# Reordering attention and FFN hand-offs in a hand-synchronised macaron block: per-row release of the down projection, earlier transposes of the first two probability tiles, an earlier V product for the second batch, and later bias additions

A Trainium2 kernel in raw Bass, reviewed for correctness before it was run.

## The reference

~~~python
import numpy as np
import jax
import jax.numpy as jnp
def _softmax(x, axis=-1):
    return jax.nn.softmax(x, axis=axis)
def _gelu(x):
    return jax.nn.gelu(x, approximate=True)
def _silu(x):
    return jax.nn.silu(x)
def _sigmoid(x):
    return jax.nn.sigmoid(x)
def _layernorm(x, axis=-1, eps=1e-05):
    m = jnp.mean(x, axis=axis, keepdims=True)
    v = jnp.var(x, axis=axis, keepdims=True)
    return (x - m) / jnp.sqrt(v + eps)
def _scatter_add(tgt, idx, src, axis=0):
    return tgt.at[idx].add(src)
def _segment_sum(src, seg, n):
    return jax.ops.segment_sum(src, seg, n)
kernel_name = 'mk_macaron_d1_jaxref_r8_f7350b'
def setup_inputs(seed: int=0):
    np.random.seed(seed)
    _w = jnp.asarray
    def _L0_attn_setup():
        import jax, jax.numpy as jnp
        import numpy as np
        H = 512
        D = H // 4
        key = jax.random.key(seed)
        k1, k2, k3, k4, k5 = jax.random.split(key, 5)
        x = jax.random.normal(k1, (4, 512, H), dtype=jnp.float32)
        s_in = 1.0 / np.sqrt(H)
        Wqkv = jax.random.normal(k2, (H, 3 * D), dtype=jnp.float32) * s_in
        bqkv = jax.random.normal(k3, (3 * D,), dtype=jnp.float32) * 0.01
        Wo = jax.random.normal(k4, (D, H), dtype=jnp.float32) * (1.0 / np.sqrt(D))
        bo = jax.random.normal(k5, (H,), dtype=jnp.float32) * 0.01
        return {'x': x, 'Wqkv': Wqkv, 'bqkv': bqkv, 'Wo': Wo, 'bo': bo}
    _L0_attn_in = _L0_attn_setup()
    def _L0_ffn_setup():
        import jax, jax.numpy as jnp
        import numpy as np
        HID = 512
        INTER = 1376
        BITS = 4
        PACK = 8
        MAXQ = 15
        GROUP = 128
        def _dequant(qweight, scales, qzeros, g_idx):
            shifts = jnp.arange(PACK, dtype=jnp.uint32) * BITS
            qw = qweight.astype(jnp.uint32)
            w = (qw[:, None, :] >> shifts[None, :, None] & MAXQ).reshape(-1, qweight.shape[1])
            qz = qzeros.astype(jnp.uint32)
            z = ((qz[:, :, None] >> shifts[None, None, :] & MAXQ) + 1).reshape(qzeros.shape[0], -1)
            s = scales[g_idx]
            return (w.astype(scales.dtype) - z[g_idx].astype(scales.dtype)) * s
        key = jax.random.key(seed)
        ks = jax.random.split(key, 16)
        def qw(k, K, N):
            return jax.random.randint(k, (K // PACK, N), 0, 2147483647, dtype=jnp.int32)
        def qz(k, G, N):
            return jax.random.randint(k, (G, N // PACK), 0, 2147483647, dtype=jnp.int32)
        def sc(k, G, N):
            return jax.random.uniform(k, (G, N), jnp.float32, 0.001, 0.01)
        Gk = HID // GROUP
        Gd = INTER // GROUP
        return {'x': jax.random.normal(ks[0], (4, 256, HID), jnp.float32), 'gate_qweight': qw(ks[1], HID, INTER), 'gate_scales': sc(ks[2], Gk, INTER), 'gate_qzeros': qz(ks[3], Gk, INTER), 'gate_g_idx': (jnp.arange(HID) // GROUP).astype(jnp.int32), 'up_qweight': qw(ks[4], HID, INTER), 'up_scales': sc(ks[5], Gk, INTER), 'up_qzeros': qz(ks[6], Gk, INTER), 'up_g_idx': (jnp.arange(HID) // GROUP).astype(jnp.int32), 'down_qweight': qw(ks[7], INTER, HID), 'down_scales': sc(ks[8], Gd, HID), 'down_qzeros': qz(ks[9], Gd, HID), 'down_g_idx': (jnp.arange(INTER) // GROUP).astype(jnp.int32)}
    _L0_ffn_in = _L0_ffn_setup()
    _d = {'L0_attn_x': _L0_attn_in['x'], 'L0_attn_Wqkv': _L0_attn_in['Wqkv'], 'L0_attn_bqkv': _L0_attn_in['bqkv'], 'L0_attn_Wo': _L0_attn_in['Wo'], 'L0_attn_bo': _L0_attn_in['bo'], 'L0_ffn_gate_qweight': _L0_ffn_in['gate_qweight'], 'L0_ffn_gate_scales': _L0_ffn_in['gate_scales'], 'L0_ffn_gate_qzeros': _L0_ffn_in['gate_qzeros'], 'L0_ffn_gate_g_idx': _L0_ffn_in['gate_g_idx'], 'L0_ffn_up_qweight': _L0_ffn_in['up_qweight'], 'L0_ffn_up_scales': _L0_ffn_in['up_scales'], 'L0_ffn_up_qzeros': _L0_ffn_in['up_qzeros'], 'L0_ffn_up_g_idx': _L0_ffn_in['up_g_idx'], 'L0_ffn_down_qweight': _L0_ffn_in['down_qweight'], 'L0_ffn_down_scales': _L0_ffn_in['down_scales'], 'L0_ffn_down_qzeros': _L0_ffn_in['down_qzeros'], 'L0_ffn_down_g_idx': _L0_ffn_in['down_g_idx']}
    _x0 = _d['L0_attn_x']
    _d['L0_attn_x'] = jax.random.normal(jax.random.fold_in(jax.random.key(seed), 1), (2, 1024, 512), dtype=_x0.dtype)
    del _x0
    return _d
def reference(L0_attn_x, L0_attn_Wqkv, L0_attn_bqkv, L0_attn_Wo, L0_attn_bo, L0_ffn_gate_qweight, L0_ffn_gate_scales, L0_ffn_gate_qzeros, L0_ffn_gate_g_idx, L0_ffn_up_qweight, L0_ffn_up_scales, L0_ffn_up_qzeros, L0_ffn_up_g_idx, L0_ffn_down_qweight, L0_ffn_down_scales, L0_ffn_down_qzeros, L0_ffn_down_g_idx):
    def _L0_attn_ref(x, Wqkv, bqkv, Wo, bo):
        import jax, jax.numpy as jnp
        import numpy as np
        H = 512
        D = H // 4
        B, S, C = x.shape
        d = C // 4
        qkv = jnp.einsum('bsc,cf->bsf', x, Wqkv) + bqkv
        qkv = qkv.reshape(B, S, 3, d)
        q, k, v = (qkv[:, :, 0], qkv[:, :, 1], qkv[:, :, 2])
        scale = 1.0 / jnp.sqrt(jnp.float32(d)).astype(x.dtype)
        attn = jnp.einsum('bqd,bkd->bqk', q, k) * scale
        attn = jax.nn.softmax(attn, axis=-1)
        out = jnp.einsum('bqk,bkd->bqd', attn, v)
        return jnp.einsum('bqd,dc->bqc', out, Wo) + bo
    def _L0_ffn_ref(x, gate_qweight, gate_scales, gate_qzeros, gate_g_idx, up_qweight, up_scales, up_qzeros, up_g_idx, down_qweight, down_scales, down_qzeros, down_g_idx):
        import jax, jax.numpy as jnp
        import numpy as np
        HID = 512
        INTER = 1376
        BITS = 4
        PACK = 8
        MAXQ = 15
        GROUP = 128
        def _dequant(qweight, scales, qzeros, g_idx):
            shifts = jnp.arange(PACK, dtype=jnp.uint32) * BITS
            qw = qweight.astype(jnp.uint32)
            w = (qw[:, None, :] >> shifts[None, :, None] & MAXQ).reshape(-1, qweight.shape[1])
            qz = qzeros.astype(jnp.uint32)
            z = ((qz[:, :, None] >> shifts[None, None, :] & MAXQ) + 1).reshape(qzeros.shape[0], -1)
            s = scales[g_idx]
            return (w.astype(scales.dtype) - z[g_idx].astype(scales.dtype)) * s
        Wg = _dequant(gate_qweight, gate_scales, gate_qzeros, gate_g_idx)
        Wu = _dequant(up_qweight, up_scales, up_qzeros, up_g_idx)
        Wd = _dequant(down_qweight, down_scales, down_qzeros, down_g_idx)
        xf = x.reshape(-1, x.shape[-1])
        h = jax.nn.silu(xf @ Wg) * (xf @ Wu)
        out = h @ Wd
        return out.reshape(x.shape[:-1] + (Wd.shape[1],))
    x = L0_attn_x
    x = x + 0.5 * _L0_ffn_ref(_layernorm(x, axis=-1), L0_ffn_gate_qweight, L0_ffn_gate_scales, L0_ffn_gate_qzeros, L0_ffn_gate_g_idx, L0_ffn_up_qweight, L0_ffn_up_scales, L0_ffn_up_qzeros, L0_ffn_up_g_idx, L0_ffn_down_qweight, L0_ffn_down_scales, L0_ffn_down_qzeros, L0_ffn_down_g_idx)
    x = x + _L0_attn_ref(_layernorm(x, axis=-1), L0_attn_Wqkv, L0_attn_bqkv, L0_attn_Wo, L0_attn_bo)
    x = x + 0.5 * _L0_ffn_ref(_layernorm(x, axis=-1), L0_ffn_gate_qweight, L0_ffn_gate_scales, L0_ffn_gate_qzeros, L0_ffn_gate_g_idx, L0_ffn_up_qweight, L0_ffn_up_scales, L0_ffn_up_qzeros, L0_ffn_up_g_idx, L0_ffn_down_qweight, L0_ffn_down_scales, L0_ffn_down_qzeros, L0_ffn_down_g_idx)
    return x
_drawn_inputs = setup_inputs
def setup_inputs(seed=0):
    import zlib
    import numpy as np
    out = dict(_drawn_inputs(seed))
    spreads = {}
    factors = {'L0_attn_bqkv': 6.9, 'L0_attn_bo': 7.613}
    for name, (base, spread) in spreads.items():
        noise = np.random.default_rng([zlib.crc32(name.encode()), seed]).standard_normal(out[name].shape)
        drawn = base * np.exp(spread * noise) if base else spread * noise
        out[name] = jnp.asarray(drawn.astype(out[name].dtype))
    for name, factor in factors.items():
        out[name] = (out[name] * factor).astype(out[name].dtype)
    return out
~~~

## The kernel before

This version passed the check below.

Parts that the change does not touch are left out, as marked.

~~~python
from contextlib import ExitStack
import numpy as np
import concourse.bass as bass
from concourse import mybir
F32 = mybir.dt.float32
F32R = mybir.dt.float32r
BF16 = mybir.dt.bfloat16
I32 = mybir.dt.int32
ALU = mybir.AluOpType
ACT = mybir.ActivationFunctionType
AX_X = mybir.AxisListType.X
P = 128
TOKENS, HID, INTER = 2048, 512, 1376
PACK, BITS, GROUP = 8, 4, 128
ROWS = 512
ROUNDS = TOKENS // ROWS
RT = ROWS // P
KT = HID // P
NT = -(-INTER // P)
GK, GD = HID // GROUP, INTER // GROUP
HEAD = HID // 4
SEQ = 1024
QT = SEQ // P
EPS = 1e-5
SCALE = float(np.float32(1.0) / np.sqrt(np.float32(HEAD)))
PASSES = ((0, 0), (0, 1), (1, 0))
UNITS = 3 * NT
QSLOTS = 6
ITEM_QKV = UNITS
ITEM_O = UNITS + KT
ITEM_FFN = (0, UNITS + KT + 1)
Z_ROW = 32
FOLD = 64
D_TILES = 6
D_COLS = D_TILES * P
D_FROM = INTER - D_COLS
def width(i):
    return min(P, INTER - i * P)
def macaron(nc, x, w_qkv, b_qkv, w_o, b_o, packed, scales, zeros, g_idx, ident, shifts, groups, out):
    ctx = ExitStack()
    with ctx:
# ... lines 42 to 48 left out
        wgu_at = at[0]
        wgu = place("wgu", [P, NT, 2, 2, KT, P], F32R)
        wd_at = at[0]
        wd = place("wd", [P, NT, 2, HID], F32R)
        xT = place("xT", [P, 2, KT, ROWS], F32R)
        xn = place("xn", [P, RT, HID], F32)
# ... lines 55 to 83 left out
        SC = GK * INTER // P
        ZP = 16
        ZC = GK * INTER // PACK // ZP
        SP_D, SC_D = 8 * GD, HID // 8
        ZP_D, ZC_D = 4 * GD, HID // PACK // 4
# ... lines 89 to 120 left out
        rinv = place_over("rinv", [P, QT], F32)
        assert over[0] <= wd_at + NT * 2 * HID * 4
        def x_rows(t):
            return xn_odd if isinstance(t, int) and t in (5, 7) else xn
        def x_turned(t):
            return xT_odd if isinstance(t, int) and t in (5, 7) else xT
        XN_LOADS = {6: 5, 7: 2, 8: 6}
        ps = ctx.enter_context(nc.psum_tensor("ps", [P, 8, 512], F32))
        TURN_BANK = (2, 3, 0, 1)
        Z_BANK, S_BANK, DOWN_BANK = 2, 3, 4
        def pair_of(dequant, i):
            return i % 2 if not dequant else 0 if i else 2
        def turn_bank(t, k):
            return 4 + k if isinstance(t, int) and t == 0 else TURN_BANK[k]
        PT_BANK, PV_BANK, OUT_BANK = 2, 0, 1
        Q_BANK, K_BANK, V_BANK, VT_BANK = (5, 1), (6, 4), (4, 0), (7, 0)
        QKV_ORDER = ((2, 0, 1), (1, 2, 0))
        stream = nc.dram_tensor("stream", [2 * TOKENS, HID], F32, kind="Internal").ap()
        def sem(name):
            return ctx.enter_context(nc.semaphore(name))
        d_small, d_grp, d_cut_gu, d_cut_d, d_idx_gu, d_idx_d, d_xn, d_xn_odd, d_bqkv, d_wo, d_bo = (
            sem(n) for n in ("d_small", "d_grp", "d_cut_gu", "d_cut_d", "d_idx_gu", "d_idx_d", "d_xn", "d_xn_odd", "d_bqkv", "d_wo", "d_bo"))
        d_q = [sem(f"d_q{n}") for n in range(QSLOTS)]
        d_tab = [sem(f"d_tab{n}") for n in range(4)]
        d_wf = [sem(f"d_wf{n}") for n in range(2)]
        d_x0 = [sem(f"d_x0{n}") for n in range(RT)]
        d_res = [sem(f"d_res{n}") for n in range(RT)]
        d_st = [sem(f"d_st{n}") for n in range(RT)]
        s_gate, s_up, s_down, s_turn, s_sz = (sem(n) for n in ("s_gate", "s_up", "s_down", "s_turn", "s_sz"))
        s_qkv, s_vturn, s_score, s_pturn, s_pv, s_proj = (
            sem(n) for n in ("s_qkv", "s_vturn", "s_score", "s_pturn", "s_pv", "s_proj"))
        s_silu, s_hhi, s_xhi, s_whi, s_qkvhi, s_exp, s_phi, s_ohi, s_out = (
            sem(n) for n in ("s_silu", "s_hhi", "s_xhi", "s_whi", "s_qkvhi", "s_exp", "s_phi", "s_ohi", "s_out"))
        s_h, s_hlo, s_xlo, s_sum, s_bn, s_var, s_ln, s_int, s_unp, s_wf, s_tab, s_oh = (
            sem(n) for n in ("s_h", "s_hlo", "s_xlo", "s_sum", "s_bn", "s_var", "s_ln", "s_int", "s_unp", "s_wf", "s_tab", "s_oh"))
        s_qkvlo, s_max, s_nmx, s_plo, s_olo, s_rinv, s_last = (
            sem(n) for n in ("s_qkvlo", "s_max", "s_nmx", "s_plo", "s_olo", "s_rinv", "s_last"))
        s_cst, s_cut, s_ohd, s_rstd, s_wlo, s_xb, s_att = (
            sem(n) for n in ("s_cst", "s_cut", "s_ohd", "s_rstd", "s_wlo", "s_xb", "s_att"))
        def by_dve(b, j):
            return b == 1 and j >= QT - 2
        def out_bank(b, j):
            return DOWN_BANK + 2 + j % 2 if by_dve(b, j) else OUT_BANK
        def f32(ap):
            return ap.bitcast(F32)
        def unit(u):
            return u % 3, u // 3
        def unit_view(u, flat):
            m, i = unit(u)
            if m == 2:
                return flat[0:width(i), :]
            return flat.rearrange("p (k c) -> p k c", k=KT)[:, :, 0:width(i)]
# ... lines 173 to 208 left out
        CUT_STEPS, ZERO_STEPS = 5, PACK + 1
# ... lines 210 to 226 left out
        GU_COLS, DOWN_COLS = slice(0, HID), slice(HID, HID + D_COLS)
        block = ctx.enter_context(nc.Block())
        @block.sync
        def _(sp):
            def load_round(dram, first, t):
                odd = x_rows(t) is xn_odd
                sp.wait_ge(s_turn, KT * (t - (1 if odd or t in (6, 8) else 0)) if isinstance(t, int) else KT * t)
                sp.dma_start(x_rows(t)[:, :, :], row_tiles(dram, first)).then_inc(d_xn_odd if odd else d_xn, 16)
            def load_residual(dram, first, t, slots=range(RT)):
# ... lines 236 to 285 left out
            def ffn(phase):
# ... lines 287 to 309 left out
                if phase == 0:
                    for k in range(KT):
                        item = ITEM_QKV + k
                        sp.wait_ge(s_wlo, item - 1)
                        sp.dma_start(wf[:, item % 2, 0:3 * HEAD], w_qkv[k * P:(k + 1) * P, :]).then_inc(d_wf[item % 2], 16)
                    sp.wait_ge(s_up, NT * c + 4)
                    load_round(stream, ROWS, 5)
                    load_round(stream, 2 * ROWS, 6)
                    sp.wait_ge(s_up, NT * c + 6)
                    sp.wait_ge(s_wlo, ITEM_O - 1)
                    sp.dma_start(wf[:, ITEM_O % 2, :], w_o).then_inc(d_wo, 16)
# ... lines 321 to 352 left out
        def _(pe):
            def product(bank_ap, lhs, rhs, first, last):
                for n, (a, b) in enumerate(PASSES):
                    mm = pe.matmul(bank_ap, lhs(a), rhs(b), start=first and n == 0, stop=last and n == 2)
                return mm
            def turn(t, kts):
                for k in kts:
                    for r in range(RT):
                        mm = pe.transpose(ps[:, turn_bank(t, k), r * P:(r + 1) * P], x_rows(t)[:, r, k * P:(k + 1) * P],
                                          idt[:, :])
                    mm.then_inc(s_turn, 1)
            def gate_up(i, m, pair, kts=range(KT), by_tile=False):
                w = width(i)
                for k in kts:
                    if by_tile:
                        pe.wait_ge(s_xlo, k + 1)
                    mm = product(ps[0:w, 2 * pair + m, :], lambda h: wgu[:, i, h, m, k, 0:w], lambda h: xT[:, h, k, :],
                                 k == 0, k == KT - 1)
                if k == KT - 1:
                    mm.then_inc((s_gate, s_up)[m], 1)
            def down(i, n):
                w = width(i)
                pe.wait_ge(s_hlo, n + 1)
                for r in range(RT):
                    mm = product(ps[:, DOWN_BANK + r, :], lambda h: hT[0:w, i % 2, h, r * P:(r + 1) * P],
                                 lambda h: wd[0:w, i, h, :], i == 0, i == NT - 1)
                mm.then_inc(s_down, 1)
            def scales_zeros(phase, u):
                if u >= UNITS:
                    return
                m, i = unit(u)
                w = width(i)
                if u:
                    if phase == 0 and u in (2, 3 * D_TILES + 2):
                        if u == 2:
                            pe.wait_ge(s_oh, 4)
                        pe.wait_ge(d_tab[2 if u == 2 else 3], 64)
                    pe.wait_ge(s_wf, UNITS * phase + u)
                g = (GK, GK, GD)[m]
                row = FOLD if m == 1 or (m == 2 and i >= D_TILES) else 0
                for rows, bank in ((slice(row + Z_ROW, row + Z_ROW + g), Z_BANK), (slice(row, row + 3 * g), S_BANK)):
                    if m == 2:
                        col = i * P - (D_FROM if row else 0)
                        mm = pe.matmul(ps[0:w, bank, :], oh_d[rows, col:col + w], tab_d[rows, :], start=True, stop=True)
                    else:
                        for k in range(KT):
                            mm = pe.matmul(ps[:, bank, k * P:k * P + w], oh_gu[rows, k * P:(k + 1) * P],
                                           tab_gu[rows, i * P:i * P + w], start=True, stop=True)
                mm.then_inc(s_sz, 1)
            def ffn_round(phase, c, dequant, turn_next):
                f, t, item = 4 * phase + c, 8 * phase + c, ITEM_FFN[phase]
                if not dequant or phase:
                    pe.wait_ge(s_xlo, KT * (t + 1))
                for i in range(NT):
                    n = NT * f + i
                    pair = pair_of(dequant, i)
                    if dequant:
# ... lines 410 to 412 left out
                    elif i >= 2:
                        pe.wait_ge(s_h, n - 1)
                    if dequant and i == 0:
                        gate_up(0, 0, pair, (0, 1), by_tile=phase == 0)
                        if phase:
# ... lines 418 to 426 left out
                        continue
                    if dequant and i == 1:
                        gate_up(i, 0, pair, (0, 1))
                        scales_zeros(phase, 5)
# ... lines 431 to 439 left out
                    if i == 0:
                        continue
                    if i == NT - 1:
                        break
                    if i == 1:
# ... lines 445 to 451 left out
                    if dequant:
                        scales_zeros(phase, 3 * i + 5)
                n = NT * f + NT - 1
                if turn_next:
                    pe.wait_ge(s_ln, RT * (t + 2))
# ... lines 457 to 461 left out
                if dequant:
                    pe.wait_ge(s_wlo, item + UNITS)
                down(NT - 2, n - 1)
                if turn_next:
                    pe.wait_ge(s_h, n + 1)
                    turn(t + 1, (2, 3))
                down(NT - 1, n)
            def qkv_product(a, j):
                half = a % 2
                src = x_turned(4 + a)
                for k in range(KT):
                    if j == QKV_ORDER[half][0]:
                        pe.wait_ge(s_xlo, KT * (4 + a) + k + 1)
                    mm = product(ps[:, (Q_BANK, K_BANK, V_BANK)[j][half], :], lambda h: wq[:, h, k, j * HEAD:(j + 1) * HEAD],
                                 lambda h: src[:, h, k, :], k == 0, k == KT - 1)
                mm.then_inc(s_qkv, 1)
            def turn_v(a):
                pe.wait_ge(s_qkvhi, 4 * a + (2 if a % 2 else 1))
                for r in range(RT):
                    mm = pe.transpose(ps[:, VT_BANK[a % 2], r * P:(r + 1) * P], vt[:, r * P:(r + 1) * P], idt[:, :])
                mm.then_inc(s_vturn, 1)
            def qkv_first(a):
                t = 4 + a
                if a == 0:
                    pe.wait_ge(s_ln, RT * (t + 2))
                    pe.wait_ge(s_xlo, KT * (t + 1))
                    turn(t + 1, range(KT))
                    pe.wait_ge(s_sum, RT * ROUNDS - 3)
                    pe.wait_ge(s_wlo, ITEM_O)
                    qkv_product(a, 2)
                    pe.wait_ge(s_sum, RT * ROUNDS)
                qkv_product(a, 0)
                qkv_product(a, 1)
                if a:
                    pe.wait_ge(s_out, QT)
                    turn(t + 1, (2, 3))
                turn_v(a)
            def qkv_second(a):
                t, b = 4 + a, a // 2
                pe.wait_ge(s_qkvhi, 4 * (a - 1) + 1)
                qkv_product(a, 1)
                pe.wait_ge(s_ln, RT * (t + 2))
                turn(t + 1, range(KT))
                pe.wait_ge(s_qkvlo, 3 * a + 1)
                score(b, 0)
                score(b, 1)
                pe.wait_ge(s_xlo, KT * (t + 1) + 3)
                qkv_product(a, 2)
                pe.wait_ge(s_xlo, KT * (t + 1) + 4)
                qkv_product(a, 0)
                turn_v(a)
            def score(b, j):
                m = QT * b + j
                if j >= 2:
                    pe.wait_ge(s_exp, m - 1)
                for half in range(2):
                    mm = product(ps[:, 4 + 2 * (j % 2) + half, :], lambda h: qT[:, h, j * P:(j + 1) * P],
                                 lambda h: kT[:, h, half * 512:(half + 1) * 512], True, True)
                mm.then_inc(s_score, 1)
            def turn_p(b, j):
                m = QT * b + j
                pe.wait_ge(s_exp, m + 1)
                for half in range(2):
                    if j:
                        pe.wait_ge(s_plo, 2 * m + half - 1)
                    for k in range(4):
                        c = half * 4 + k
                        mm = pe.transpose(ps[:, PT_BANK + half, k * P:(k + 1) * P], pr[:, j % 2, c * P:(c + 1) * P], idt[:, :])
                    mm.then_inc(s_pturn, 1)
            def pv(b, g):
                pe.wait_ge(s_plo, 2 * QT * b + 4 * g + 4)
                if g:
                    pe.wait_ge(s_olo, 4 * b + g)
                for c in range(QT):
                    mm = product(ps[:, PV_BANK, 0:2 * P], lambda h: v[:, h, c, :], lambda h: pT[:, g % 2, h, c, :],
                                 c == 0, c == QT - 1)
                mm.then_inc(s_pv, 1)
            def project(b, j):
                g = j // 2
                pe.wait_ge(s_olo, 4 * b + g + 1)
                if j and not by_dve(b, j):
                    pe.wait_ge(s_out, QT * b + j)
                product(ps[:, out_bank(b, j), :], lambda h: oT[:, g % 2, h, (j % 2) * P:(j % 2 + 1) * P],
# ... lines 545 to 548 left out
            pe.wait_ge(d_small, 32)
            keep_warm(10)
            for r in range(RT):
                pe.wait_ge(s_ln, r + 1)
                for k in range(KT):
                    mm = pe.transpose(ps[:, turn_bank(0, k), r * P:(r + 1) * P], xn[:, r, k * P:(k + 1) * P], idt[:, :])
                    if r == RT - 1:
                        mm.then_inc(s_turn, 1)
            pe.wait_ge(d_tab[0], 64)
            pe.wait_ge(s_oh, 3)
            scales_zeros(0, 0)
            keep_warm(6)
            pe.wait_ge(d_tab[1], 64)
            scales_zeros(0, 1)
            keep_warm(6)
            ffn_round(0, 0, True, True)
            with pe.Fori(1, ROUNDS) as c:
                ffn_round(0, c, False, True)
            for b in range(2):
                qkv_first(2 * b)
                qkv_second(2 * b + 1)
                for g in range(QT // 2):
                    for j in (2 * g, 2 * g + 1):
                        turn_p(b, j)
                        if g:
                            if j == 2:
                                pe.wait_ge(s_wlo, ITEM_O + 1)
                            project(b, j - 2)
                        if g < 3:
                            score(b, j + 2)
                    if g == 0:
                        pe.wait_ge(s_qkvlo, 3 * (2 * b + 2))
                    if b and g == 3:
                        pe.wait_ge(s_plo, 4 * QT)
                        scales_zeros(1, 0)
                    pv(b, g)
                if b:
                    scales_zeros(1, 1)
                else:
                    pe.wait_ge(s_exp, QT)
                    qkv_product(2, 2)
                    pe.wait_ge(s_ln, RT * 8)
                    turn(7, (0, 1))
                project(b, QT - 2)
                project(b, QT - 1)
            pe.wait_ge(s_out, 2 * QT - 2)
            ffn_round(1, 0, True, True)
            with pe.Fori(1, ROUNDS - 1) as c:
                ffn_round(1, c, False, True)
            ffn_round(1, ROUNDS - 1, False, False)
        @block.scalar
        def _(act):
            def x_hi(t, kts=range(KT)):
                for k in kts:
                    act.wait_ge(s_turn, KT * t + k + 1)
                    act.activation(x_turned(t)[:, 0, k, :], ps[:, turn_bank(t, k), :], ACT.Copy).then_inc(s_xhi, 1)
            def w_hi(phase, u):
                if u >= UNITS:
                    return
                item = ITEM_FFN[phase] + u
                act.wait_ge(s_wf, UNITS * phase + u + 1)
                act.activation(unit_weights(u, 0), unit_view(u, wf[:, item % 2, :]), ACT.Copy).then_inc(s_whi, 1)
            def ffn_round(phase, c, dequant, turn_next, last_of_first=False):
                f, t = 4 * phase + c, 8 * phase + c
                if dequant and phase == 0:
                    w_hi(phase, 1)
                for i in range(NT):
                    n = NT * f + i
                    w = width(i)
                    pair = pair_of(dequant, i)
                    act.wait_ge(s_gate, n + 1)
                    if not dequant or phase or i >= 2:
                        act.wait_ge(s_hlo, n - 1)
                    act.activation(hs[0:w, i % 2, :], ps[0:w, 2 * pair, :], ACT.Silu).then_inc(s_silu, 1)
                    if dequant:
                        if phase and i == 2:
                            act.wait_ge(s_last, 2)
                        for u in (2, 3) if i == 0 else (3 * i + 3,):
                            w_hi(phase, u)
                    act.wait_ge(s_h, n + 1)
                    if not dequant or phase or i >= 2:
                        act.wait_ge(s_down, n - 1)
                    act.activation(hT[0:w, i % 2, 0, :], hs[0:w, i % 2, :], ACT.Copy).then_inc(s_hhi, 1)
                    if dequant:
                        w_hi(phase, 3 * i + 4)
                        w_hi(phase, 3 * i + 5)
                    if last_of_first and 1 <= i <= KT:
                        slot = (ITEM_QKV + i - 1) % 2
                        act.wait_ge(d_wf[slot], 16 * ((i + 1) // 2))
# ... lines 638 to 647 left out
            x_hi(0)
            w_hi(0, 0)
            ffn_round(0, 0, True, True)
            with act.Fori(1, ROUNDS - 1) as c:
# ... lines 652 to 655 left out
            act.activation(wo[:, 0, :], wf[:, ITEM_O % 2, :], ACT.Copy).then_inc(s_whi, 1)
            def p_hi(b, j):
                m, g = QT * b + j, j // 2
                for half in range(2):
                    act.wait_ge(s_pturn, 2 * m + half + 1)
                    if g >= 2 and j % 2 == 0 and half == 0:
                        act.wait_ge(s_pv, 4 * b + g - 1)
                    act.activation(pT[:, g % 2, 0, 4 * half:4 * half + 4, (j % 2) * P:(j % 2 + 1) * P],
                                   ps[:, PT_BANK + half, :].rearrange("p (k c) -> p k c", k=4), ACT.Copy).then_inc(s_phi, 1)
            def exp(b, j):
# ... lines 666 to 669 left out
                act.activation(pr[:, j % 2, :], ps[:, 4 + 2 * (j % 2):6 + 2 * (j % 2), :].rearrange("p a c -> p (a c)"), ACT.Exp,
                               bias=nmx[:, j:j + 1], scale=SCALE, accum_out=sums[:, j:j + 1]).then_inc(s_exp, 1)
            def scaled(b, j):
                m = QT * b + j
# ... lines 674 to 677 left out
                act.activation(osb[:, j % 2, :], ps[:, OUT_BANK, :], ACT.Copy, scale=rinv[:, j:j + 1]).then_inc(s_out, 1)
            def v_bias(a):
                act.wait_ge(s_qkv, 3 * a + (2 if a % 2 else 1))
                act.activation(vt[:, :], ps[:, V_BANK[a % 2], :], ACT.Identity, bias=bqkv[:, 2:3]).then_inc(s_qkvhi, 1)
# ... lines 682 to 684 left out
                act.activation(dst[:, 0, half * ROWS:(half + 1) * ROWS], ps[:, (Q_BANK, K_BANK)[j][half], :], ACT.Identity,
                               bias=bqkv[:, j:j + 1]).then_inc(s_qkvhi, 1)
            def v_hi(a):
                half = a % 2
                act.wait_ge(s_vturn, a + 1)
                act.activation(v[:, 0, 4 * half:4 * half + 4, :].rearrange("p c d -> p (c d)"), ps[:, VT_BANK[half], :], ACT.Copy)\
                    .then_inc(s_qkvhi, 1)
            for b in range(2):
                a = 2 * b
                if b == 0:
                    x_hi(5)
                    v_bias(0)
                qk_hi(a, 0, qT)
                qk_hi(a, 1, kT)
                if b:
                    x_hi(5 + a, (2, 3))
                v_hi(a)
                a = 2 * b + 1
                qk_hi(a, 1, kT)
                x_hi(5 + a)
                exp(b, 0)
                exp(b, 1)
                v_bias(a)
                qk_hi(a, 0, qT)
                v_hi(a)
                for g in range(QT // 2):
                    for j in (2 * g, 2 * g + 1):
                        p_hi(b, j)
                        if g:
                            scaled(b, j - 2)
                    if g < 3:
                        exp(b, 2 * g + 2)
                        exp(b, 2 * g + 3)
                    if b and g == 3:
                        w_hi(1, 0)
                    act.wait_ge(s_pv, 4 * b + g + 1)
                    if g >= 2:
                        act.wait_ge(s_proj, QT * b + 2 * g - 2)
                    act.activation(oT[:, g % 2, 0, :], ps[:, PV_BANK, 0:2 * P], ACT.Copy).then_inc(s_ohi, 1)
                if b:
                    w_hi(1, 1)
                else:
                    v_bias(2)
                    x_hi(7, (0, 1))
                    scaled(b, QT - 2)
                    scaled(b, QT - 1)
            ffn_round(1, 0, True, True)
            with act.Fori(1, ROUNDS - 1) as c:
                ffn_round(1, c, False, True)
            ffn_round(1, ROUNDS - 1, False, False)
        @block.vector
        def _(dve):
            def ln_stats(t, tiles, n_load=None):
                if n_load is not None:
                    dve.wait_ge(d_xn_odd if x_rows(t) is xn_odd else d_xn, 16 * n_load)
                for r in tiles:
                    if isinstance(t, int) and t == 0:
                        dve.wait_ge(d_x0[r], 16)
                    dve.bn_stats(stats[:, r, :], x_rows(t)[:, r, :]).then_inc(s_bn, 1)
            def ln_var(t):
                dve.wait_ge(s_bn, RT * (t + 1))
                dve.memset(spare[:, :], 0.0)
                for r in range(RT):
                    aggr = dve.bn_aggr(mv[:, r, :], stats[:, r, :])
                aggr.then_inc(s_var, 1)
                dve.wait_ge(s_var, 2 * t + 1)
# ... lines 751 to 771 left out
            def dequantise(phase, u, unpack_next=True):
# ... lines 773 to 776 left out
                dve.wait_ge(s_unp, n + 1)
                dve.wait_ge(s_sz, n + 1)
                dve.tensor_tensor(out=unit_view(u, wi[:, :]), in0=flat, in1=unit_view(u, ps[:, Z_BANK, :]),
                                  op=ALU.subtract).then_inc(s_int, 1)
# ... lines 781 to 787 left out
            def ffn_round(phase, c, dequant, turn_next, last_of_first=False):
                f, t = 4 * phase + c, 8 * phase + c
                if dequant and phase == 0:
                    dequantise(phase, 1)
                    dve.wait_ge(s_ohd, 2)
                    one_hot(dve, compare, DOWN_COLS, 1, oh_d[:, :])
                for i in range(NT):
                    n = NT * f + i
                    w = width(i)
                    pair = pair_of(dequant, i)
                    if dequant:
                        for u in (2, 3, 4) if i == 0 else (3 * i + 3,):
                            dequantise(phase, u)
                            if phase and u == 2:
                                total(1, QT - 2)
                                total(1, QT - 1)
                    dve.wait_ge(s_up, n + 1)
                    dve.wait_ge(s_silu, n + 1)
                    dve.tensor_tensor(out=hs[0:w, i % 2, :], in0=hs[0:w, i % 2, :], in1=ps[0:w, 2 * pair + 1, :],
                                      op=ALU.mult).then_inc(s_h, 1)
                    if dequant and i:
                        dequantise(phase, 3 * i + 4)
                    if turn_next:
                        if i in (2, 3):
                            ln_stats(t + 1, (2 * i - 4, 2 * i - 3), (c + 1 if phase == 0 else c + 7) if i == 2 else None)
                        if i == 4:
                            ln_var(t + 1)
                        if i in (5, 6):
                            ln_apply(t + 1, (2 * i - 10, 2 * i - 9))
                    if last_of_first:
                        if i in (7, 8):
                            ln_stats(5, (2 * i - 14, 2 * i - 13), 1 if i == 7 else None)
                        if i == 9:
                            ln_var(5)
                        if i == 10:
                            ln_apply(5, range(RT))
                    dve.wait_ge(s_hhi, n + 1)
                    dve.tensor_tensor(out=hT[0:w, i % 2, 1, :], in0=hs[0:w, i % 2, :], in1=f32(hT[0:w, i % 2, 0, :]),
                                      op=ALU.subtract).then_inc(s_hlo, 1)
                    if dequant:
                        dequantise(phase, 3 * i + 5)
                if turn_next:
                    x_lo(t + 1)
                dve.wait_ge(s_down, NT * (f + 1))
                for r in range(RT):
                    dve.wait_ge(d_res[r], 16 * (t + 1))
                    dve.scalar_tensor_tensor(out=xres[:, r, :], in0=ps[:, DOWN_BANK + r, :], scalar=0.5, in1=xres[:, r, :],
                                             op0=ALU.mult, op1=ALU.add).then_inc(s_sum, 1)
            dve.wait_ge(d_cut_gu, 64)
            tables = maker(dve, s_tab)
            unpack_zeros(dve, tables, *cuts[0])
            ln_stats(0, range(RT))
            ln_var(0)
            dve.wait_ge(d_grp, 16)
            dve.wait_ge(d_idx_gu, 32)
            compare = maker(dve, s_oh)
            clamp_and_compare(dve, compare, GU_COLS, GK, 0, oh_gu[:, :])
            one_hot(dve, compare, GU_COLS, 0, oh_gu[:, :])
            ln_apply(0, range(RT))
            dve.wait_ge(d_small, 32)
            unpack(0, 0)
            dve.wait_ge(d_cut_d, 32)
            unpack_zeros(dve, tables, *cuts[1])
            dequantise(0, 0, unpack_next=False)
            x_lo(0)
            unpack(0, 1)
            ffn_round(0, 0, True, True)
            with dve.Fori(1, ROUNDS - 1) as c:
                ffn_round(0, c, False, True)
            ffn_round(0, ROUNDS - 1, False, True, last_of_first=True)
            def maximum(b, j):
# ... lines 859 to 863 left out
                dve.tensor_scalar(nmx[:, j:j + 1], mx[:, j:j + 1], -SCALE, None, ALU.mult).then_inc(s_nmx, 1)
            def p_lo(b, j):
                m, g = QT * b + j, j // 2
                for half in range(2):
# ... lines 868 to 872 left out
            def inverse(b, j):
                dve.wait_ge(s_exp, QT * b + j + 1)
                dve.reciprocal(rinv[:, j:j + 1], sums[:, j:j + 1]).then_inc(s_rinv, 1)
            def total(b, j):
# ... lines 877 to 891 left out
                rows_ = slice(4 * half, 4 * half + 4)
                dve.tensor_tensor(out=v[:, 1, rows_, :].rearrange("p c d -> p (c d)"), in0=ps[:, VT_BANK[half], :],
                                  in1=f32(v[:, 0, rows_, :]).rearrange("p c d -> p (c d)"), op=ALU.subtract)\
                    .then_inc(s_qkvlo, 1)
            for b in range(2):
                a, t = 2 * b, 6 + 2 * b
                if b == 0:
                    x_lo(5)
                ln_stats(t, range(RT), XN_LOADS[t])
                ln_var(t)
                qk_lo(a, 0, qT)
                ln_apply(t, range(RT))
                qk_lo(a, 1, kT)
                if b:
                    x_lo(5 + a, (2, 3))
                v_lo(a)
                a, t = 2 * b + 1, None if b else 7
                qk_lo(a, 1, kT)
                x_lo(5 + a)
                maximum(b, 0)
                maximum(b, 1)
                if t:
                    ln_stats(t, range(RT), XN_LOADS[t])
                qk_lo(a, 0, qT)
                v_lo(a)
                for g in range(QT // 2):
                    p_lo(b, 2 * g)
                    if g < 3:
                        maximum(b, 2 * g + 2)
                    p_lo(b, 2 * g + 1)
                    inverse(b, 2 * g)
                    inverse(b, 2 * g + 1)
                    if g < 3:
                        maximum(b, 2 * g + 3)
                    if t and g == 1:
                        ln_var(t)
                    if t and g == 3:
                        ln_apply(t, range(RT))
                    if b and g == 3:
                        unpack(1, 0)
                        dequantise(1, 0)
                    dve.wait_ge(s_ohi, 4 * b + g + 1)
                    dve.tensor_tensor(out=oT[:, g % 2, 1, :], in0=ps[:, PV_BANK, 0:2 * P], in1=f32(oT[:, g % 2, 0, :]),
                                      op=ALU.subtract).then_inc(s_olo, 1)
                if b:
                    dequantise(1, 1)
                else:
                    x_lo(7, (0, 1))
            ffn_round(1, 0, True, True)
            with dve.Fori(1, ROUNDS - 1) as c:
                ffn_round(1, c, False, True)
            ffn_round(1, ROUNDS - 1, False, False)
        @block.gpsimd
        def _(pool):
# ... lines 946 to 985 left out
            pool.wait_ge(s_whi, ITEM_O + 1)
            pool.tensor_tensor(out=wo[:, 1, :], in0=wf[:, ITEM_O % 2, :], in1=f32(wo[:, 0, :]), op=ALU.subtract).then_inc(s_wlo, 1)
            pool.wait_ge(d_bo, 16)
            def add_bias(b, tiles):
                for j in tiles:
                    r = j % RT
                    pool.wait_ge(d_res[r], 16 * (5 + 2 * b + j // RT))
                    pool.tensor_tensor(out=xres[:, r, :], in0=xres[:, r, :], in1=bo[:, :], op=ALU.add).then_inc(s_xb, 1)
            def total(b, j):
                pool.wait_ge(s_out, QT * b + j + 1)
                pool.tensor_tensor(out=xres[:, j % RT, :], in0=xres[:, j % RT, :], in1=osb[:, j % 2, :], op=ALU.add)\
                    .then_inc(s_att, 1)
            for b in range(2):
                deviation(6 + 2 * b)
                add_bias(b, range(RT))
                if b == 0:
                    deviation(7)
                for j in range(QT):
                    if not by_dve(b, j):
                        pool.wait_ge(s_xb, QT * b + j + 1)
                        total(b, j)
                    if b and j == RT - 1:
                        w_lo(1, 0)
                    if 1 <= j <= RT:
                        add_bias(b, [j - 1 + RT])
            ffn(1)
def kernel(**inputs):
    import concourse.bacc as bacc
    from concourse.bass_utils import run_bass_kernel_spmd
    nc = bacc.Bacc("TRN2", target_bir_lowering=False, num_devices=1)
    arrays = {}
    def take(name, a):
        a = np.ascontiguousarray(a)
        arrays[name] = a
        return nc.dram_tensor(name, a.shape, mybir.dt.from_np(a.dtype), kind="ExternalInput").ap()
    src = {k: take(f"in_{k}", np.asarray(v)) for k, v in inputs.items()}
    ident = take("in_ident", np.eye(P, dtype=np.float32))
    shifts = take("in_shifts", (BITS * (np.arange(P) % PACK)).astype(np.int32)[:, None])
    rows = np.arange(P) % FOLD
    group = np.stack([rows % GK, np.where(rows < Z_ROW, rows % GD, rows - Z_ROW)], 1)
    groups = take("in_groups", np.concatenate([group, group - [GK, GD]], 1).astype(np.float32))
    out = nc.dram_tensor("out_0", (TOKENS, HID), F32, kind="ExternalOutput").ap()
    mats = ("gate", "up", "down")
    macaron(nc, src["L0_attn_x"].rearrange("b s c -> (b s) c"), src["L0_attn_Wqkv"], src["L0_attn_bqkv"],
            src["L0_attn_Wo"], src["L0_attn_bo"], [src[f"L0_ffn_{m}_qweight"] for m in mats],
            [src[f"L0_ffn_{m}_scales"] for m in mats], [src[f"L0_ffn_{m}_qzeros"] for m in mats],
            [src[f"L0_ffn_{m}_g_idx"] for m in mats], ident, shifts, groups, out)
    r = run_bass_kernel_spmd(nc, [arrays], core_ids=[0])
    return r.results[0]["out_0"].reshape(inputs["L0_attn_x"].shape)
~~~

## The change

The change aims to close idle gaps without altering the arithmetic. The last down-projection tile signals each finished row tile through a new semaphore `s_rows`, so the Vector engine can add residuals while later rows are still multiplied. The first two probability tiles of each batch are transposed and split among the remaining QKV steps instead of after them. Batch 1's first V product moves ahead of the last PV product of batch 0, and GpSimd adds the output bias one tile later.

~~~diff
--- before.py
+++ after.py
@@ -145,9 +145,10 @@
         d_wf = [sem(f"d_wf{n}") for n in range(2)]
         d_x0 = [sem(f"d_x0{n}") for n in range(RT)]
         d_res = [sem(f"d_res{n}") for n in range(RT)]
         d_st = [sem(f"d_st{n}") for n in range(RT)]
-        s_gate, s_up, s_down, s_turn, s_sz = (sem(n) for n in ("s_gate", "s_up", "s_down", "s_turn", "s_sz"))
+        s_gate, s_up, s_down, s_rows, s_turn, s_sz = (
+            sem(n) for n in ("s_gate", "s_up", "s_down", "s_rows", "s_turn", "s_sz"))
         s_qkv, s_vturn, s_score, s_pturn, s_pv, s_proj = (
             sem(n) for n in ("s_qkv", "s_vturn", "s_score", "s_pturn", "s_pv", "s_proj"))
         s_silu, s_hhi, s_xhi, s_whi, s_qkvhi, s_exp, s_phi, s_ohi, s_out = (
             sem(n) for n in ("s_silu", "s_hhi", "s_xhi", "s_whi", "s_qkvhi", "s_exp", "s_phi", "s_ohi", "s_out"))
@@ -375,8 +376,10 @@
                 pe.wait_ge(s_hlo, n + 1)
                 for r in range(RT):
                     mm = product(ps[:, DOWN_BANK + r, :], lambda h: hT[0:w, i % 2, h, r * P:(r + 1) * P],
                                  lambda h: wd[0:w, i, h, :], i == 0, i == NT - 1)
+                    if i == NT - 1 and r < RT - 1:
+                        mm.then_inc(s_rows, 1)
                 mm.then_inc(s_down, 1)
             def scales_zeros(phase, u):
                 if u >= UNITS:
                     return
@@ -506,10 +509,12 @@
                 score(b, 0)
                 score(b, 1)
                 pe.wait_ge(s_xlo, KT * (t + 1) + 3)
                 qkv_product(a, 2)
+                turn_p(b, 0)
                 pe.wait_ge(s_xlo, KT * (t + 1) + 4)
                 qkv_product(a, 0)
+                turn_p(b, 1)
                 turn_v(a)
             def score(b, j):
                 m = QT * b + j
                 if j >= 2:
@@ -568,10 +573,10 @@
                 qkv_first(2 * b)
                 qkv_second(2 * b + 1)
                 for g in range(QT // 2):
                     for j in (2 * g, 2 * g + 1):
-                        turn_p(b, j)
                         if g:
+                            turn_p(b, j)
                             if j == 2:
                                 pe.wait_ge(s_wlo, ITEM_O + 1)
                             project(b, j - 2)
                         if g < 3:
@@ -580,14 +585,15 @@
                         pe.wait_ge(s_qkvlo, 3 * (2 * b + 2))
                     if b and g == 3:
                         pe.wait_ge(s_plo, 4 * QT)
                         scales_zeros(1, 0)
+                    if b == 0 and g == 3:
+                        pe.wait_ge(s_exp, QT)
+                        qkv_product(2, 2)
                     pv(b, g)
                 if b:
                     scales_zeros(1, 1)
                 else:
-                    pe.wait_ge(s_exp, QT)
-                    qkv_product(2, 2)
                     pe.wait_ge(s_ln, RT * 8)
                     turn(7, (0, 1))
                 project(b, QT - 2)
                 project(b, QT - 1)
@@ -704,28 +710,32 @@
                 x_hi(5 + a)
                 exp(b, 0)
                 exp(b, 1)
                 v_bias(a)
+                p_hi(b, 0)
                 qk_hi(a, 0, qT)
+                p_hi(b, 1)
                 v_hi(a)
                 for g in range(QT // 2):
                     for j in (2 * g, 2 * g + 1):
-                        p_hi(b, j)
                         if g:
+                            p_hi(b, j)
                             scaled(b, j - 2)
                     if g < 3:
                         exp(b, 2 * g + 2)
                         exp(b, 2 * g + 3)
-                    if b and g == 3:
-                        w_hi(1, 0)
+                    if g == 3:
+                        if b:
+                            w_hi(1, 0)
+                        else:
+                            v_bias(2)
                     act.wait_ge(s_pv, 4 * b + g + 1)
                     if g >= 2:
                         act.wait_ge(s_proj, QT * b + 2 * g - 2)
                     act.activation(oT[:, g % 2, 0, :], ps[:, PV_BANK, 0:2 * P], ACT.Copy).then_inc(s_ohi, 1)
                 if b:
                     w_hi(1, 1)
                 else:
-                    v_bias(2)
                     x_hi(7, (0, 1))
                     scaled(b, QT - 2)
                     scaled(b, QT - 1)
             ffn_round(1, 0, True, True)
@@ -827,10 +837,13 @@
                     if dequant:
                         dequantise(phase, 3 * i + 5)
                 if turn_next:
                     x_lo(t + 1)
-                dve.wait_ge(s_down, NT * (f + 1))
                 for r in range(RT):
+                    if r < RT - 1:
+                        dve.wait_ge(s_rows, (RT - 1) * f + r + 1)
+                    else:
+                        dve.wait_ge(s_down, NT * (f + 1))
                     dve.wait_ge(d_res[r], 16 * (t + 1))
                     dve.scalar_tensor_tensor(out=xres[:, r, :], in0=ps[:, DOWN_BANK + r, :], scalar=0.5, in1=xres[:, r, :],
                                              op0=ALU.mult, op1=ALU.add).then_inc(s_sum, 1)
             dve.wait_ge(d_cut_gu, 64)
@@ -911,15 +924,19 @@
                 maximum(b, 0)
                 maximum(b, 1)
                 if t:
                     ln_stats(t, range(RT), XN_LOADS[t])
+                p_lo(b, 0)
                 qk_lo(a, 0, qT)
+                p_lo(b, 1)
                 v_lo(a)
                 for g in range(QT // 2):
-                    p_lo(b, 2 * g)
+                    if g:
+                        p_lo(b, 2 * g)
                     if g < 3:
                         maximum(b, 2 * g + 2)
-                    p_lo(b, 2 * g + 1)
+                    if g:
+                        p_lo(b, 2 * g + 1)
                     inverse(b, 2 * g)
                     inverse(b, 2 * g + 1)
                     if g < 3:
                         maximum(b, 2 * g + 3)
@@ -1005,10 +1022,10 @@
                         pool.wait_ge(s_xb, QT * b + j + 1)
                         total(b, j)
                     if b and j == RT - 1:
                         w_lo(1, 0)
-                    if 1 <= j <= RT:
-                        add_bias(b, [j - 1 + RT])
+                    if 2 <= j <= RT + 1:
+                        add_bias(b, [j - 2 + RT])
             ffn(1)
 def kernel(**inputs):
     import concourse.bacc as bacc
     from concourse.bass_utils import run_bass_kernel_spmd
~~~

## The check

The check is the build for the chip, then a run in the instruction-level simulator with its race detector on. The run must end, and the outputs must be finite and agree with the reference within bounds. The ways it can end:

A. it passes
B. a data race: two accesses to the same memory (SBUF, PSUM or DRAM) that nothing orders, a PSUM bank conflict among them
C. a semaphore race: a wait that different increments can meet, or an increment or clear that is not ordered with a wait and can change what the wait sees
D. deadlock or hang: instructions wait on each other for ever, whether the build finds the cycle, the simulator stops, or the run times out
E. NaN or inf turns up in an output or on the way
F. wrong values: finite, but they differ from the reference by more than the check allows
G. a read of memory that was never written or still holds another tile's data, or an access out of bounds
H. the build refuses the kernel: no space, an operand or instruction that the hardware rules do not allow, or a check of the builder such as low-precision accumulation
I. the chip stops the program with an error

## The review, before the run

**PSUM banks 2 and 3, early `turn_p(b, 0)`.** This is the riskiest move.
- `turn(t + 1, range(KT))` fills banks 2, 3, 0, 1. `x_hi` and then `x_lo` read them in that order.
- `turn_p(b, 0)` has no `s_plo` wait, so it relies on `pe.wait_ge(s_xlo, KT * (t + 1) + 3)` just above. That covers tiles 0 to 2, hence banks 2, 3 and 0. The ScalarE reads are covered too, since each low part is the PSUM value minus the high part already written.
- `turn_p(b, 1)` waits for `s_plo` at 16b+1 and 16b+2, which are the two halves of `p_lo(b, 0)`. Safe.

**Cycle check in `qkv_second`.**
- PE order: scores 0 and 1, V product, `turn_p(b,0)`, Q product, `turn_p(b,1)`, `turn_v`.
- ACT order: `exp` 0 and 1, `v_bias`, `p_hi(b,0)`, `qk_hi`, `p_hi(b,1)`, `v_hi`.
- DVE order: `maximum` 0 and 1, `ln_stats(7)` for b=0, `p_lo(b,0)`, `qk_lo`, `p_lo(b,1)`, `v_lo`.
- Every wait points to an earlier step in these lists.
- `ln_stats(7)` stands between PE and `turn_p(0,1)`. Its load needs `s_turn` ≥ 24, reached by `turn(5)` in `qkv_first`. It already preceded all attention output, so it cannot depend on that output.
- `turn_v` still waits for `s_qkvhi` 4a+2, that is K and the V bias. The `s_qkvhi` and `s_qkvlo` orders are unchanged.

**pT and pr.**
- For b=1, `p_hi(1,0)` rewrites `pT[:, 0]`. ACT has already waited for `s_pv` up to 4 in batch 0.
- `pv(b,0)` still needs `s_plo` ≥ 16b+4. The loop skips tiles 0 and 1 on all three engines under the same `if g`, so each tile is processed once.
- The overlay listing is partly hidden. The overlay's shapes total about 107 KB against 135 KB for `wgu` plus `wd`, so `vt` and `pT` need not alias.

**Early `qkv_product(2, 2)`.**
- It writes bank 4, last used by `score(0, 6)`. `s_exp` ≥ 8 means its readers are finished.
- `xT` for t=6 is complete and is not rewritten until `x_hi(8)`.
- `v_bias(2)` waits for `s_qkv` 7. PE issues that product before `pv(0,3)`, and ACT waits for `s_pv` 4 only afterwards.
- `vt` is free, because `v_hi(1)` waited for `s_vturn` 2.
- `turn(7, (0, 1))` stays after `pv(0,3)`, whose `s_plo` ≥ 16 frees banks 2 and 3.

**`s_rows`.**
- There are three increments per round, on the last matmul of rows 0 to 2 when `i == NT - 1`. Row 3 keeps `s_down`, so no instruction gets two increments.
- The DVE wait is 3f+r+1 with f = 4·phase+c. Round 0 waits for 1, 2, 3 and round 7 for 22, 23, 24, equal to the totals. The value is affine in `c`, like the existing waits.
- DVE reads bank 4+r while PE writes a later bank. The Trainium skill's PSUM page makes collisions a matter of the same bank and quadrant, so this is allowed.
- Reuse of these banks is still gated by `s_sum`. `qkv_first(0)` needs 13 for bank 4 and then 16.
- An early `s_sum` leaves only `hT` and `wd` tile 10 being read. Tile 10 begins at offset 131072, where only `mx`, `nmx`, `sums` and `rinv` overlap it, and these are written only after the attention scores, which PE issues later.

**GpSimd bias order.**
- Tiles 4 to 7 are biased after totals 2 to 5, so `total(b, 4)` finds `s_xb` at 8b+5.
- For b=1, `w_lo(1,0)` now precedes `add_bias` of tile 5. It needs `w_hi(1,0)`, after `scaled(1,5)`, which reuses the `osb` slot read by `total(1,3)`. That total is already done.
- DVE's tiles 6 and 7 get their bias at j=4 and j=5, before `ffn(1)`. Residual loads get more time, not less.

**Numerics, shapes, space.** Operands and accumulation order are unchanged. One semaphore is added, for about 83 in all.

The least trusted place is `turn_p(b, 0)` in `qkv_second`, with hidden overlays and hidden `exp`/`p_lo` waits behind it.

A 92%, B 3%, C 1%, D 2%, E 0%, F 1%, G 0.5%, H 0.5%, I 0%.

Forecast: A.

## The result

The version passed the check.

## Which parts matter

Each of these was run through the same check:

- the change without its part at lines 584 to 589 (from `pv(b, g)`) of the kernel before: passed the check
- the change without its part at lines 831 to 1010 (from `dve.wait_ge(s_down, NT * (f + 1))`) of the kernel before: deadlocked ("DeadlockException: Deadlock detected! / simulate(): machine quiescent with 56 timeline(s) still parked — deadlock: /   core 0 I-2098: parked on DeviceAcquire { device: Engine { engine: PE, component: WAIT_STAGE }, role: OTHER, parts: DeviceParts { mask: 65535, mode: 0 } }")

## Why

**PE, ScalarE and VectorE moved together.** The second run decides here. It left out the block at 831 to 1010, which holds VectorE's new places for `p_lo`, the `s_rows` waits and GpSimd's bias shift, and it deadlocked. In that mixture the orders are:

- PE: `turn_p(b, 0)`, `qkv_product(a, 0)`, `turn_p(b, 1)`, `turn_v(a)`.
- ScalarE: `p_hi(b, 0)`, `qk_hi(a, 0, qT)`, `p_hi(b, 1)`, `v_hi(a)`.
- VectorE, as before: `qk_lo(a, 0, qT)`, `v_lo(a)`, and only then `p_lo(b, 0)`.

For b = 0, j = 1, the line `pe.wait_ge(s_plo, 2 * m + half - 1)` asks for `s_plo` 1. Only `p_lo(0, 0)` gives that, and it follows `v_lo`. `v_lo` reads `VT_BANK`, which `turn_v` fills, and the high part, which `v_hi` writes. On PE, `turn_v` comes after `turn_p(b, 1)`. So PE waits for VectorE, and VectorE waits for PE through ScalarE.

The printed message, a timeline parked on acquiring PE's wait stage, fits this. It shows one of 56 parked timelines, and the waits inside `v_lo` are left out of the listing, so this is the reading of the code order. The run does not separate the three items in that block. The other two do not explain a deadlock: without its waits `s_rows` is merely counted, and the old bias order passed in the earlier kernel.

In the full change VectorE runs `p_lo(b, 0)`, `qk_lo`, `p_lo(b, 1)`, `v_lo`, and each printed wait points backwards.

**Banks 2 and 3.** `turn_p(b, 0)` has no `s_plo` wait, because of `if j:`. The turned x tiles in these banks are k = 0 and 1 of `TURN_BANK`. `pe.wait_ge(s_xlo, KT * (t + 1) + 3)` covers k = 0, 1 and 2, so both banks have been read. The call's own `pe.wait_ge(s_exp, m + 1)` points the same way: VectorE runs `x_lo(5 + a)` before the `maximum(b, 0)` that writes the `nmx` column which `exp(b, 0)` takes as bias.

**`qkv_product(2, 2)` around `pv(0, 3)`.** The first run put PE's product back behind `pv` while ScalarE's `v_bias(2)` stayed before its `s_pv` wait, and it passed. `pv(0, 3)` needs `s_plo` 16 and `s_olo` 3, neither of which depends on `v_bias(2)`. PE therefore reaches the product in either order, and ScalarE just waits longer. In the new place, `pe.wait_ge(s_exp, QT)` keeps bank 4 safe: its last user before the product was `score(0, 6)`.

**`s_rows`.** Each round gives three increments, on rows 0 to 2 of the last tile, and row 3 keeps `s_down`. VectorE waits for `(RT - 1) * f + r + 1`, so f = 7 ends at 24 = 3 × 8. With `RT * f` the second round (f = 1) would already wait for 7 when only 6 increments had been given, and hang (not run). VectorE reads bank 4 + r while PE writes a later bank.

**Bias order.** Tiles 4 to 7 are biased after totals 2 to 5, so `total(b, 4)` waits for `s_xb` 8b + 5, which tile 4's bias has already given after total 2.

**Not settled.** No run isolates `s_rows`, the bias shift, or the PE or ScalarE half of the probability moves. Which waits in the omitted lines of `exp`, `p_lo` and `v_lo` close the remaining pairs cannot be read here; the race detector's silence covers them. No timing is shown.

## On a chip

The pass leaves open whether the hand-offs hold and save time on silicon. For VectorE reading bank 4 + r while PE writes a later bank, the Trainium skill's "PSUM — Partial Sum Buffer" reports accesses to different banks running clean, and says an increment attached to the matmul fires on completion, as `mm.then_inc(s_rows, 1)` needs. For the gain in time, nothing is shown.

## The review in hindsight

The forecast was right. The deciding step was the "Cycle check in `qkv_second`", which listed the three engines' orders side by side and found that "Every wait points to an earlier step in these lists". The run that left VectorE's side out deadlocked, so this was a place where the change could have hung. The bank argument for `turn_p(b, 0)`, resting on `s_xlo` + 3, also names a line that orders the reuse.

The review correctly placed the early `qkv_product(2, 2)` among the safe items: the run with PE's product back after `pv` passed too, so its position is not critical. It named `turn_p(b, 0)` as least trusted. The runs point slightly later, to `turn_p(b, 1)`, whose `s_plo` wait depends on VectorE's new order.

The printed declarations add up to 82 semaphores, close to the review's "about 83". Against the 256 on the core, of which some are reserved, this changes nothing.

## What to carry to other kernels

When a step shared by several in-order engines moves earlier, move its part on every engine and write the orders side by side. Here the same change with VectorE's block left behind deadlocked. A move whose consumer only waits longer is different: the product passed both before and behind `pv`, so ask of each wait whether its producer sits behind another wait that depends on the waiter.
